# A change to a kernel

A Trainium2 kernel in raw Bass. Each change is traced through the code before it is run; then its result is given, and at the end why.

## The kernel

This version passes the check below. Parts that the changes do not touch are left out, as marked.

~~~python
import itertools
from contextlib import ExitStack, contextmanager
import numpy as np
import concourse.bass as bass
from concourse import mybir
P = 128
F32 = mybir.dt.float32
I32 = mybir.dt.int32
ALU = mybir.AluOpType
ACT = mybir.ActivationFunctionType
AXX = mybir.AxisListType.X
BIG = 1e30
EPS = 1e-5
OFF_TABLE = 65536.0
STEPS = 6
class Stage:
    count = 0
    def __init__(self, nc):
        self.nc, self.sems, self.ctx = nc, [], ExitStack()
# ... lines 20 to 23 left out
    def sb(self, name, shape, dt=F32, n=None):
        if n is None:
            return self.ctx.enter_context(self.nc.sbuf_tensor(self.tag + name, shape, dt))
        return [self.ctx.enter_context(self.nc.sbuf_tensor(f"{self.tag}{name}{i}", shape, dt)) for i in range(n)]
    def ps(self, name, n):
        return [self.ctx.enter_context(self.nc.psum_tensor(f"{self.tag}{name}{i}", [P, 512], F32)) for i in range(n)]
    def sem(self, name, n=None):
        got = [self.nc.alloc_semaphore(self.tag + (name if n is None else f"{name}{i}")) for i in range(n or 1)]
        self.sems += got
        return got[0] if n is None else got
# ... lines 34 to 38 left out
def upto(sems, u, j, back=0, inc=1):
    n = len(sems)
    assert back <= n
    return sems[(u - back) % n], (j + 1 if u >= back else j + 0) * inc
class Chain:
    def __init__(self, eng, sem, per=None, turn=0):
        self.eng, self.sem, self.per = eng, sem, per
        self.base, self.k = (0 if per is None else turn * per), 0
# ... lines 47 to 49 left out
    def wait(self):
        self.eng.wait_ge(self.sem, self.base + self.k)
    def close(self):
        assert self.k == self.per, (self.k, self.per)
def heads(ap, h):
    return ap.rearrange("p (h j) -> p h j", h=h)
def col(ap, t):
    return ap[:, bass.ds(t, 1)]
def tile_of(tab, t):
    return tab[bass.ds(t, 1)].rearrange("o p d -> (o p) d")
class Net:
    def __init__(self, nc, a, ctx, edge_ctx):
        self.nc, self.a = nc, a
        self.N, self.D = a["x"].shape
        self.T = T = a["key_rows"].shape[0]
        self.R = R = T * P
        self.H, self.DE = 8, a["edge_attr_t"].shape[0]
        D, H = self.D, self.H
        self.C = C = D // P
        assert T % 4 == 0 and T <= P and C == 2 and self.N < OFF_TABLE
# ... lines 70 to 76 stand in the diff
        self.msg = dram("msg", [T, P, D])
        self.x3 = dram("x3", [T, P, D])
        self.h = dram("h", [2 * R, D])
        self.h2 = dram("h2", [2 * R, D])
        self.eq_tab = dram("eq_tab", [T, P, P])
        self.ends = dram("ends", [T, 2, D])
        self.rep = dram("rep", [self.N, 1], I32)
        sb = lambda name, shape, dt=F32: ctx.enter_context(nc.sbuf_tensor(name, shape, dt))
# ... lines 85 to 89 left out
        self.c12 = sb("c12", [P, D])
        self.col_names = ["b1", "bm1", "b_in"]
        self.cols = sb("cols", [P, 3, C])
        self.ident = sb("ident", [P, P])
        self.ones = sb("ones", [P, P])
        self.neg_half = sb("neg_half", [P, 8])
        self.index = sb("index", [P, T, 4], I32)
        self.upper = sb("upper", [T, T])
        self.table_row = sb("table_row", [P, T], I32)
# ... lines 99 to 104 stand in the diff
        self.w1x = sb("w1x", [P, C, D + 2 * H])
        self.w1s = sb("w1s", [P, C, D + H])
        self.w2 = sb("w2", [P, C, D])
        self.w_qv = sb("w_qv", [P, C, 2 * D])
        self.w_k = sb("w_k", [P, C, D])
# ... lines 110 to 114 left out
        self.att2 = sb("att2", [P, 2, D])
# ... lines 116 to 132 left out
        self.dots2 = sb("dots2", [P, 3, T])
        self.b1_dot = sb("b1_dot", [P, 1])
        self.scores = sb("scores", [P, 3 * H, T])
        self.passed = nc.alloc_semaphore("waits_passed")
def hold(net, eng, sem, value):
    eng.wait_ge(sem, value)
    eng.sem_inc(net.passed, 1)
class Segments:
    def __init__(self, net, st):
        T, H = net.T, net.H
        self.net, self.T = net, T
# ... lines 144 to 146 left out
        self.ends = st.sb("seg_ends", [T, 2, H])
        self.cross = st.sb("seg_cross", [T, 2, H])
        self.ask = st.sem("seg_ask")
        self.got = st.sem("seg_got")
        self.bank = st.ps("seg_bank", 4)
        self.asked = 0
        self.given = 0
    def cross_pe(self, pe, n, is_max):
        T, net, nc, bank = self.T, self.net, self.net.nc, self.bank
# ... lines 156 to 173 left out
        T, net, nc, m = self.T, self.net, self.net.nc, n * P
        V = nc.vector
# ... lines 176 to 196 left out
        T, net, nc, m = self.T, self.net, self.net.nc, n * P
        V = nc.vector
# ... lines 199 to 227 left out
def setup(net):
    nc, a, T, D, H, C, N, R = net.nc, net.a, net.T, net.D, net.H, net.C, net.N, net.R
    with Stage(nc) as st:
        key_in_i = st.sb("key_in_i", [P, T], I32)
        key_int = st.sb("key_int", [T, P + 1], I32)
# ... lines 233 to 247 left out
        loaded = st.sem("loaded")
# ... lines 249 to 258 left out
        chain = st.sem("dve_chain")
# ... lines 260 to 266 left out
        bank = st.ps("setup_bank", 4)
        block = st.ctx.enter_context(nc.Block())
# ... lines 269 to 282 left out
        def _(sp):
            with nc.allow_non_contiguous_dma("three biases as columns, once"):
                for dst, src in loads:
                    sp.dma_start(dst, src).then_inc(loaded, 16)
# ... lines 287 to 335 left out
        def _(act):
            act.wait_ge(transposed, 1)
            for m in range(C):
                mv = nc.scalar.activation(w1t[:, m, :], bank[m][:, 0:D], ACT.Copy)
            mv.then_inc(w1t_ready, 1)
            act.wait_ge(transposed, 2)
            for c in range(C):
                mv = nc.scalar.activation(net.w12[:, c, :], bank[2 + c][:, 0:D], ACT.Copy)
            mv.then_inc(w12_ready, 1)
        @block.vector
        def _(dve):
# ... lines 347 to 380 left out
            for k in range(2):
# ... lines 382 to 387 left out
                V.tensor_copy(net.att2[:, k, :], bank[1][:, 0:D]).then_inc(v_used, 1)
            dve.wait_ge(v_used, 2)
            ch.wait()
            ch(V.tensor_tensor(prod[:], net.att2[:, 0, :], net.att2[:, 1, :], ALU.add))
            ch.wait()
            ch(V.tensor_tensor(prod[:], prod[:], net.bc["b1"][:], ALU.mult))
            ch.wait()
# ... lines 395 to 400 stand in the diff
            ch(V.tensor_copy(pos_row[:], pos_row_i[:]))
            ch.wait()
            ch(V.tensor_scalar(diag[:, 0, :], net.ident[0:T, 0:T], key[:, 1:2], None, ALU.mult))
            ch(V.tensor_scalar(diag[:, 1, :], net.ident[0:T, 0:T], key[:, P - 1:P], None, ALU.mult))
            ch.wait()
            dve.sem_inc(diag_ready, 1)
            same = heads(net.same[:], H)
            ch(V.tensor_tensor(same[:, :, 2:P], key[:, 2:P].unsqueeze(1).broadcast_to([T, H, P - 2]),
                               key[:, 1:P - 1].unsqueeze(1).broadcast_to([T, H, P - 2]), ALU.is_equal))
# ... lines 410 to 454 left out
def ln_stats(net, dve, chain, j, S, ready, parts, var, slots=None):
    V = net.nc.vector
    slots = range(len(chain)) if slots is None else slots
# ... lines 458 to 474 left out
def dev_shift(net, gp, s, n, dev, shift, value):
    inv_dev(net, s, n).then_inc(dev, 1)
    hold(net, gp, dev, value)
    net.nc.gpsimd.tensor_tensor(s[:, 12:12 + n], s[:, 8:8 + n], s[:, 20:20 + n], ALU.mult).then_inc(shift, 1)
def normed_act(net, out, x, s, i):
    return net.nc.scalar.activation(out, x, ACT.Identity, bias=s[:, 12 + i:13 + i], scale=s[:, 20 + i:21 + i])
# ... lines 481 to 491 left out
def rows2(net, tab, t, i):
    return tab[bass.ds(t * P + i * net.R, P), :]
def keys_of(net, t):
    return net.a["key_out"][bass.ds(t, 1), :].broadcast_to([P, P])
def gather(net, out, table, index):
    return net.nc.gpsimd.indirect_dma_start(out, None, table, bass.IndirectOffsetOnAxis(index, 0))
class Unmet:
    G, POWERS, POWERED = 2, 4, 8
    def __init__(self, net, ctx, tag, units):
        nc = net.nc
        self.net, self.nc, self.D, self.C, self.N, self.tag, self.ctx = net, nc, net.D, net.C, net.N, tag, ctx
        self.rows = self.G * P
        self.units = units
        G, C, D = self.G, net.C, net.D
        self.U = self.sb("u", [P, G, D], 2)
# ... lines 507 to 510 left out
        self.S = self.sb("small", [P, 48], 2)
        self.projected, self.u_ready, self.var1_ready, self.scales_in, self.scaled = (
            self.sem(n) for n in ("projected", "u_ready", "var1_ready", "scales_in", "scaled"))
# ... lines 514 to 518 left out
    def sb(self, name, shape, n=None):
        if n is None:
            return self.ctx.enter_context(self.nc.sbuf_tensor(f"{self.tag}_{name}", shape, F32))
        return [self.ctx.enter_context(self.nc.sbuf_tensor(f"{self.tag}_{name}{i}", shape, F32)) for i in range(n)]
    def sem(self, name):
        return self.nc.alloc_semaphore(f"{self.tag}_{name}")
# ... lines 525 to 528 left out
    def past(eng, sem, value):
        if not isinstance(value, int) or value > 0:
            eng.wait_ge(sem, value)
    def transpose(self, pe, j, u):
        pe.wait_ge(self.x3_ready, j * 2 + (u + 1))
        self.past(pe, self.x3t_ready, j * 2 + u)
        for c in range(self.C):
            for g in range(self.G):
                mm = self.nc.tensor.transpose(self.tp[:, (2 * c + g) * P:(2 * c + g + 1) * P], self.X3[u][:, g, c * P:(c + 1) * P], self.net.ident[:])
        mm.then_inc(self.x3t_made, 1)
# ... lines 539 to 554 left out
        V, s = self.nc.vector, self.S[u]
# ... lines 556 to 559 left out
        V = self.nc.vector
        ch = Chain(dve, self.z_chain, 6, j * 2 + u)
# ... lines 562 to 570 left out
        V, s = self.nc.vector, self.S[u]
# ... lines 572 to 599 left out
        G, C, D = self.G, net.C, net.D
        self.XT = self.sb("xt", [P, C, G * P], 2)
# ... lines 602 to 604 left out
        self.stored = [self.sem(f"stored{u}") for u in range(2)]
# ... lines 606 to 609 left out
        self.pr, self.tp, self.hd, self.op = pr, tp, hd, op
# ... lines 611 to 614 left out
    def load(self, sp, j, u):
        self.past(sp, self.projected, j * 2 + (u - 1))
        row = self.first_row(j, u)
        sp.dma_start(self.XT[u][:], self.net.a["x_t"][:, bass.ds(row, self.rows)].rearrange("(c p) n -> p c n", p=P)).then_inc(self.xt_in[u], 16)
    def store(self, sp, j, u):
        sp.wait_ge(self.o_ready, j * 2 + (u + 1))
        if isinstance(j, int) and 2 * j + u == self.units - 1:
            sp.wait_ge(self.stored[1 - u], (j + 1) * 16)
        row = self.first_row(j, u)
        sp.dma_start(self.net.a["out"][bass.ds(row, self.rows), :].rearrange("(g p) d -> p g d", p=P), self.W[u][:]).then_inc(self.stored[u], 16)
# ... lines 625 to 669 left out
        V = self.nc.vector
# ... lines 671 to 749 left out
class Sources(Unmet):
    POWERS, POWERED = 6, 44
    def __init__(self, net, ctx):
        super().__init__(net, ctx, "s", net.T // 2)
        G, D = self.G, net.D
# ... lines 755 to 759 left out
        self.x1_out, self.x2_out, self.h_out = ([self.sem(f"{n}_stored{u}") for u in range(2)] for n in ("x1", "x2", "h"))
# ... lines 761 to 763 left out
        self.tp, self.hh = tp, hh
# ... lines 765 to 775 left out
        net, D = self.net, self.D
# ... lines 777 to 801 left out
        V, s = self.nc.vector, self.S[u]
# ... lines 803 to 806 left out
def project1(net):
    nc, a, D, C, T, H, R = net.nc, net.a, net.D, net.C, net.T, net.H, net.R
    NX, NH, AHEAD = 6, 4, 4
    with Stage(nc) as st:
        src = Sources(net, st.ctx)
        X = st.sb("a_x", [P, 2, D], n=NX)
        XT = st.sb("a_xt", [P, 4, P], n=2)
# ... lines 814 to 816 left out
        EQ = st.sb("a_equal", [P, P], n=NH)
        KI = st.sb("a_key_in", [P, T])
        got, k_in, hs_out, hd_out, eq_out = (st.sem(f"a_{n}", m) for n, m in (
            ("gathered", NX), ("keys_loaded", NH), ("hs_stored", NH), ("hd_stored", NH), ("equal_stored", NH)))
        tp_made, xt_ready, projected_d, projected_s, projected, hs_ready, hd_ready, eq_made, ki_ready = (st.sem(f"a_{n}") for n in (
            "transposed", "xt_ready", "projected_d", "projected_s", "projected", "hs_ready", "hd_ready", "equal_made", "key_in_ready"))
        hds, hss = (st.ps(f"a_ps_{n}", 2) for n in ("d", "s"))
        tps, prs = st.ps("a_ps", 2)
        src.banks(*st.ps("a_ps_rows", 2))
        TURNS = src.units + 5
        past = src.past
        block = st.ctx.enter_context(nc.Block())
# ... lines 829 to 863 left out
            def get(t):
                if t < T:
                    past(gp, tp_made, t - NX + 1)
                    for i in range(2):
                        gather(net, X[t % NX][:, i, :], a["x"], net.index[:, t, i:i + 1]).then_inc(got[t % NX], 16)
# ... lines 869 to 958 left out
            def equal(t):
                if t < T:
                    dve.wait_ge(k_in[t % NH], 16 * (t // NH + 1))
                    past(dve, eq_out[t % NH], 16 * (t // NH))
                    V.tensor_scalar(EQ[t % NH][:], KO[t % NH][:], KI[:, t:t + 1], None, ALU.is_equal).then_inc(eq_made, 1)
# ... lines 964 to 985 left out
def softmax(net, layer):
    nc, T, H = net.nc, net.T, net.H
# ... lines 988 to 990 left out
    with Stage(nc) as st:
        L = st.sb("sm_logits", [T, H * P])
        S = st.sb("sm_own", [T, H * P])
# ... lines 994 to 996 left out
        bank = st.ps("sm_bank", 4)
        rows_ready, rows_moved, exp_ask, exp_done, w_ready, cols_ready, chain = (st.sem(f"sm_{x}") for x in (
            "rows_ready", "rows_moved", "exp_ask", "exp_done", "weights_ready", "cols_ready", "dve_chain"))
        reps_out = st.sem("sm_reps_stored")
        srcs = [(L, h) for h in range(n)] + ([(S, h) for h in range(n)] if own else [])
        block = st.ctx.enter_context(nc.Block())
# ... lines 1003 to 1046 left out
        def _(dve):
# ... lines 1048 to 1083 left out
                ch(V.tensor_scalar(W[:, 0:m], W[:, 0:m], 1e-16, None, ALU.add))
            else:
                ch(V.tensor_scalar(W[:, 0:m], W[:, 0:m], 1e-16, None, ALU.max))
            ch.wait()
            ch(V.reciprocal(W[:, 0:m], W[:, 0:m]))
            ch.wait()
# ... lines 1090 to 1095 stand in the diff
            @block.gpsimd
            def _(gp):
                for t in range(T):
                    nc.gpsimd.indirect_dma_start(net.rep, bass.IndirectOffsetOnAxis(net.index[:, t, 2:3], 0), net.index[:, t, 3:4], None,
                                                 bounds_check=net.N - 1, oob_is_err=False).then_inc(reps_out, 16)
                gp.wait_ge(reps_out, 16 * T)
class Tiles:
    def __init__(self, net, st, n):
        self.net, self.n, self.w = net, n, net.D // 2
        self.keys = st.sb("keys_out", [P, P], I32, n=n)
        self.eq = st.sb("equal", [P, P], n=n)
        self.msg = st.sb("messages", [P, net.D], n=n)
        assert n * self.w <= 512
        self.pair = st.ctx.enter_context(net.nc.psum_tensor(st.tag + "sum_banks", [P, 2, 512], F32))
        self.summed = [st.sem(f"summed_{s}_", n) for s in range(2)]
        self.msg_ready = [st.sem(f"msg_ready_{s}_", n) for s in range(2)]
        self.first_carry = st.sem("first_carry")
    def half(self, s, u, rows=P):
        return self.pair[0:rows, s, u * self.w:(u + 1) * self.w]
    def total(self, u):
        return self.pair[:, :, u * self.w:(u + 1) * self.w]
    def halves(self, ap):
        return ap.rearrange("p (s w) -> p s w", s=2)
    def start(self, dve):
        for s in range(2):
            self.net.nc.vector.memset(self.half(s, self.n - 1, 1), 0.0).then_inc(self.first_carry, 1)
        dve.wait_ge(self.first_carry, 2)
    def equal(self, dve, u, j):
        net = self.net
        dve.wait_ge(*upto(self.summed[1], u, j, back=self.n))
        return net.nc.vector.tensor_scalar(self.eq[u][:], self.keys[u][:], col(net.key_in, j * self.n + u), None, ALU.is_equal)
    def carry(self, dve, u, j):
        for s in range(2):
            dve.wait_ge(*upto(self.summed[s], u, j, back=1))
            self.net.nc.vector.tensor_copy(self.msg[u][0:1, s * self.w:(s + 1) * self.w],
                                           self.half(s, (u - 1) % self.n, 1)).then_inc(self.msg_ready[s][u], 1)
    def sum_pe(self, pe, u, j):
        for s in range(2):
            pe.wait_ge(*upto(self.msg_ready[s], u, j))
            self.net.nc.tensor.matmul(self.half(s, u), self.eq[u][:], self.msg[u][:, s * self.w:(s + 1) * self.w],
                                      start=True, stop=True).then_inc(self.summed[s][u], 1)
def following(n, j, u):
    return (j, u + 1) if u + 1 < n else (j + 1, 0)
def turns_ahead(eng, turns, first, turn):
    first(0)
    with eng.Fori(0, turns - 1) as j:
        turn(j, True)
    turn(turns - 1, False)
def weighted(net, out, x, k, n, t):
    return net.nc.vector.tensor_tensor(heads(out, n), heads(x, n),
                                       net.scores[:, k:k + n, bass.ds(t, 1)].broadcast_to([P, n, net.D // n]), ALU.mult)
def gat1(net):
    nc, a, D, T, H = net.nc, net.a, net.D, net.T, net.H
    U, TURNS = 4, T // 4
    with Stage(nc) as st:
        ti = Tiles(net, st, n=U)
        X = st.sb("b_x", [P, 2, D], n=U)
        A = st.sb("b_own", [P, D], n=U)
        O = st.sb("b_out", [P, D], n=U)
        J = st.sb("b_junk", [P, 2, D], n=U)
        d2 = st.sb("b_dots", [P, 2], n=U)
        x_in, k_in, wx, aux, o_dst, dots, done, stored = (st.sem(f"b_{n}", U) for n in (
            "x_loaded", "keys_loaded", "weighted", "own_weighted", "out_ready", "dots_ready", "tile_done", "stored"))
        is_dst = st.sb("b_is_dst", [P, T])
        behind = st.sb("b_behind", [P, T])
        reps_in, rows = st.sem("b_reps_loaded"), st.sem("b_rows_chain")
        block = st.ctx.enter_context(nc.Block())
        @block.gpsimd
        def _(gp):
            for t in range(T):
                gather(net, net.rep_i[:, t:t + 1], net.rep, net.index[:, t, 0:1]).then_inc(reps_in, 16)
        @block.sync
        def _(sp):
            def load(j, u):
                sp.wait_ge(*upto(aux, u, j, back=U))
                sp.dma_start(X[u][:, 0, :], rows2(net, net.out1, j * U + u, 1)).then_inc(x_in[u], 16)
                sp.dma_start(X[u][:, 1, :], tile_of(net.proj_dst, j * U + u)).then_inc(x_in[u], 16)
                sp.dma_start(ti.keys[u][:], keys_of(net, j * U + u)).then_inc(k_in[u], 16)
# ... lines 1174 to 1185 left out
        def _(pe):
            with pe.Fori(0, TURNS) as j:
                for u in range(U):
                    ti.sum_pe(pe, u, j)
        @block.vector
        def _(dve):
            V = nc.vector
            ti.start(dve)
            def messages(j):
# ... lines 1195 to 1204 left out
            def turn(j, more):
                dve.wait_ge(*upto(ti.summed[1], U - 1, j))
                for u in range(U):
                    dve.wait_ge(*upto(aux, u, j))
                    dve.wait_ge(*upto(stored, u, j, back=U, inc=16))
                    V.tensor_tensor(ti.halves(O[u][:]), ti.total(u), ti.halves(A[u][:]), ALU.add).then_inc(o_dst[u], 1)
                if more:
                    messages(j + 1)
                for u in range(U):
# ... lines 1214 to 1218 left out
                    dve.wait_ge(*upto(dots, u, j, inc=2))
                    V.tensor_copy(net.dots2[:, 1:3, bass.ds(t, 1)], d2[u][:].unsqueeze(2)).then_inc(done[u], 1)
# ... lines 1221 to 1224 left out
            ch(V.tensor_scalar(behind[:], net.pos[:], float(net.R), None, ALU.add))
# ... lines 1226 to 1229 left out
            ch.wait()
            ch(V.tensor_tensor(net.src_rep[:], net.src_rep[:], is_dst[:], ALU.mult))
            ch.wait()
            ch(V.tensor_tensor(net.src_rep[:], net.src_rep[:], behind[:], ALU.add))
            ch.wait()
# ... lines 1235 to 1386 stand in the diff
    with Stage(nc) as st:
        X = st.sb("e_x", [P, 2, D], n=U)
        I = st.sb("e_i", [P, 2], I32, n=U)
        XT = st.sb("e_xt", [P, 4, P], n=2)
        KV = st.sb("e_k", [P, D], n=2)
        QK = st.sb("e_qk", [P, D], n=2)
        QV = st.sb("e_qv", [P, 2, D], n=2)
        bias = st.sb("e_bias", [P, 3, D])
        bias_in = st.sem("e_bias_loaded")
        biased = st.sem("e_biased", U)
        idx, got, tp, xt, pr, kv, qk, sc, stored = (st.sem(f"e_{n}", U) for n in (
            "index_ready", "gathered", "transposed", "xt_ready", "projected", "kv_ready", "product_ready", "scored", "stored"))
        tps, qvs, kps = (st.ps(f"e_ps_{n}", 2) for n in ("t", "qv", "k"))
        block = st.ctx.enter_context(nc.Block())
        @block.sync
        def _(sp):
            for k, name in enumerate(("bq", "bv", "bk")):
                sp.dma_start(bias[:, k, :], net.a[name].partition_broadcast(P)).then_inc(bias_in, 16)
            with sp.Fori(0, TURNS) as j:
                for u in range(U):
                    sp.wait_ge(*upto(biased, u, j, inc=2))
                    sp.dma_start(tile_of(net.v_edge, j * U + u), QV[u % 2][:, 1, :]).then_inc(stored[u], 16)
            for u in range(U):
                sp.wait_ge(stored[u], 16 * TURNS)
# ... lines 1411 to 1421 left out
        def _(pe):
# ... lines 1423 to 1429 left out
            def project(j, u):
# ... lines 1431 to 1439 left out
            def turn(j, more):
                for u in range(U):
                    if more or u + 1 < U:
                        transposes(*following(U, j, u))
                    project(j, u)
# ... lines 1445 to 1447 left out
            def move(j, u):
                b = u % 2
                act.wait_ge(*upto(tp, u, j))
                act.wait_ge(*upto(pr, u, j, back=2))
                nc.scalar.activation(XT[b][:].rearrange("p k e -> p (k e)"), tps[b][:, :], ACT.Copy).then_inc(xt[u], 1)
# ... lines 1453 to 1457 left out
            def turn(j, more):
                for u in range(U):
                    if more or u + 1 < U:
                        move(*following(U, j, u))
                    keys_values(j, u)
# ... lines 1463 to 1482 left out
def attend(net):
    nc, D, T, H = net.nc, net.D, net.T, net.H
    U, TURNS = 4, T // 4
    with Stage(nc) as st:
        ti = Tiles(net, st, n=U)
        VE = st.sb("f_v", [P, D], n=U)
        X = st.sb("f_x", [P, D], n=U)
        Y = st.sb("f_y", [P, D], n=U)
        O = st.sb("f_o", [P, D], n=U)
        S = st.sb("f_small", [P, 64], n=U)
        x_in, wx, y_ready, var, dev, x2_ready, stored, chain = (st.sem(f"f_{n}", U) for n in (
            "loaded", "weighted", "y_ready", "var_ready", "dev_ready", "x2_ready", "stored", "dve_chain"))
        shift = st.sem("f_shift_ready", U)
        m_in = st.sem("f_messages_loaded", U)
        block = st.ctx.enter_context(nc.Block())
        @block.sync
        def _(sp):
            def load(j, u):
                t = j * U + u
                hold(net, sp, *upto(ti.summed[1], u, j, back=U))
                sp.dma_start(VE[u][:], tile_of(net.v_edge, t)).then_inc(m_in[u], 16)
                sp.dma_start(ti.keys[u][:], keys_of(net, t)).then_inc(m_in[u], 16)
            def load_x(j, u):
                t = j * U + u
                hold(net, sp, *upto(y_ready, u, j, back=U))
                sp.dma_start(X[u][:], rows2(net, net.x1, t, 0)).then_inc(x_in[u], 16)
# ... lines 1509 to 1524 left out
        def _(gp):
            with gp.Fori(0, TURNS) as j:
                for u in range(U):
                    hold(net, gp, *upto(var, u, j))
                    dev_shift(net, gp, S[u], 1, dev[u], shift[u], upto(dev, u, j)[1])
        @block.tensor
        def _(pe):
            with pe.Fori(0, TURNS) as j:
                for u in range(U):
                    ti.sum_pe(pe, u, j)
# ... lines 1535 to 1555 left out
def mlp(net):
    nc, a, D, C, T, R, DE = net.nc, net.a, net.D, net.C, net.T, net.R, net.DE
    G, NB = 2, 3
    N = T // G
    with Stage(nc) as st:
        X = st.sb("g_x", [P, G, D], n=NB)
        A = st.sb("g_attr", [DE + 1, G * P], n=NB)
        EQ = st.sb("g_equal", [P, G, P], n=NB)
        X2 = st.sb("g_x2", [P, G, D], n=NB)
        XT = st.sb("g_xt", [P, C, G * P], n=2)
        RL = st.sb("g_relu", [P, C, G * P])
# ... lines 1567 to 1569 left out
        Y = st.sb("g_y", [P, G, D], n=2)
        B = st.sb("g_x2_biased", [P, G, D], n=2)
        Z = st.sb("g_z", [P, G, D], n=2)
# ... lines 1573 to 1576 left out
        S = st.sb("g_small", [P, 48], n=2)
        EF = st.sb("g_ends", [T, 2, D])
        bias = st.sb("g_bias", [P, 2, D])
        got, attr_in, eq_in, x2_in = (st.sem(f"g_{n}", NB) for n in ("gathered", "attr_loaded", "eq_loaded", "x2_loaded"))
        ends_out, x3_out, h_out = (st.sem(f"g_{n}", 2) for n in ("ends_stored", "x3_stored", "h_stored"))
# ... lines 1582 to 1590 left out
        def rows(k):
            return (P, G) if k < N else (T, 1)
# ... lines 1593 to 1607 left out
            def store_ends(k):
                if 0 <= k < N:
                    sp.wait_ge(y_ready, k + 1)
                    sp.dma_start(net.ends[k * G:(k + 1) * G, :, :].rearrange("g r d -> r g d"), Y[k % 2][0:2, :, :]).then_inc(ends_out[k % 2], 16)
# ... lines 1612 to 1908 left out
def diffuse(net):
    nc, D, T, R = net.nc, net.D, net.T, net.R
    tabs = [net.h, net.h2]
    NM, NY, AHEAD, CHUNK = 10, 5, 8, 10
# ... lines 1913 to 1941 left out
            def store(s, t):
                q = s * T + t
                sp.wait_ge(added, nth(s, t))
                sp.dma_start(tabs[(s + 1) % 2][t * P:(t + 1) * P, :], Y[q % NY][:]).then_inc(stored[q % NY], 16)
# ... lines 1946 to 2053 left out
def output(net, tab):
    nc, a, D, C, T, N = net.nc, net.a, net.D, net.C, net.T, net.N
    U, TURNS = 4, T // 4
    with Stage(nc) as st:
# ... lines 2058 to 2063 left out
        S = st.sb("j_small", [P, 64], n=U)
# ... lines 2065 to 2078 left out
        def _(gp):
            with gp.Fori(0, TURNS) as j:
# ... lines 2081 to 2083 left out
                for u in range(U):
# ... lines 2085 to 2088 left out
                    nc.gpsimd.indirect_dma_start(a["out"], bass.IndirectOffsetOnAxis(I[u][:], 0), O[u][:], None,
                                                 bounds_check=N - 1, oob_is_err=False).then_inc(stored[u], 16)
# ... lines 2091 to 2093 left out
        def _(pe):
            with pe.Fori(0, TURNS) as j:
# ... lines 2096 to 2101 left out
                for u in range(U):
# ... lines 2103 to 2106 left out
                    mm.then_inc(pr[u], 1)
        @block.scalar
        def _(act):
            with act.Fori(0, TURNS) as j:
                for u in range(U):
                    act.wait_ge(*upto(tp, u, j))
                    act.wait_ge(*upto(pr, u, j, back=U))
                    nc.scalar.activation(XT[u][:].rearrange("p k e -> p (k e)"), tps[u][:, 0:D], ACT.Copy).then_inc(xt[u], 1)
        @block.vector
        def _(dve):
            V = nc.vector
            with dve.Fori(0, TURNS) as j:
                for u in range(U):
                    dve.wait_ge(*upto(x_in, u, j, inc=16))
                    V.tensor_tensor(X[u][:], X[u][:], net.bc["b_out"][:], ALU.add).then_inc(xb[u], 1)
                for u in range(U):
                    dve.wait_ge(*upto(pr, u, j))
                    dve.wait_ge(*upto(xb, u, j))
                    V.tensor_tensor(Y[u][:], prs[u][:, 0:D], X[u][:], ALU.add).then_inc(y_ready[u], 1)
                ln_stats(net, dve, chain, j, S, lambda u: dve.wait_ge(*upto(y_ready, u, j)), lambda u: [Y[u][:]], var)
                for u in range(U):
                    dve.wait_ge(*upto(dev, u, j))
                    dve.wait_ge(*upto(stored, u, j, back=U, inc=16))
                    normed(net, O[u][:], Y[u][:], S[u], 0).then_inc(o_ready[u], 1)
def build(nc, a):
    with ExitStack() as ctx:
        with ExitStack() as edge_ctx:
            net = Net(nc, a, ctx, edge_ctx)
            setup(net)
# ... lines 2136 to 2144 stand in the diff
            mlp(net)
        tab = diffuse(net)
        output(net, tab)
def layouts(x, src, dst, edge_attr):
    N, E = x.shape[0], src.shape[0]
# ... lines 2150 to 2152 left out
    tiles = lambda v, fill: np.concatenate([v, np.full(pad, fill, v.dtype)]).reshape(T, P - 1)
    key = tiles(dst, N)
# ... lines 2155 to 2157 left out
    index = np.stack([slot(tiles(src, 0)).T, slot(tiles(dst, 0)).T], axis=2)
# ... lines 2159 to 2194 left out
~~~

## The check

Each version is built for the chip and then run in the instruction-level simulator with its race detector on. The run must end, and the outputs must be finite and agree with the reference within bounds. A version can fail by a data race, a semaphore race, a deadlock, NaN or inf, wrong values, a read of memory that it has not written, or a refusal by the build. The simulator fills memory that was never written with NaN and refuses most reads of bytes that still belong to an earlier tile.

## Change 1, to the kernel above

~~~diff
--- before.py
+++ after.py
@@ -70,7 +70,6 @@
         dram = lambda name, shape, dt=F32: nc.dram_tensor(name, shape, dt).ap()
         self.proj_dst = dram("proj_dst", [T, P, D])
         self.out1 = dram("out1", [2 * R, D])
-        self.out1_src = dram("out1_src", [T, P, D])
         self.x1 = dram("x1", [2 * R, D])
         self.v_edge = dram("v_edge", [T, P, D])
         self.x2 = dram("x2", [2 * R, D])
@@ -99,6 +98,7 @@
         self.inv_deg = sb("inv_deg", [P, T])
         self.bound_row = sb("bound_row", [T, 1], I32)
         self.first_row = sb("first_row", [T, 1], I32)
+        self.bound_node = sb("bound_node", [T, 1], I32)
         self.real = sb("real", [P, 1])
         sb = lambda name, shape, dt=F32: edge_ctx.enter_context(nc.sbuf_tensor(name, shape, dt))
         self.bc.update({n: sb(f"{n}_bc", [P, D]) for n in self.bc_names[3:]})
@@ -395,6 +395,7 @@
             ch(V.tensor_reduce(net.b1_dot[:], prod[:], AXX, ALU.add))
             ch(V.tensor_copy(net.key_in[:], key_in_i[:]))
             ch(V.tensor_copy(key[:], key_int[:]))
+            ch(V.tensor_copy(net.bound_node[:], key_int[:, 1:2]))
             ch(V.tensor_copy(net.pos[:], pos_i[:]))
             ch(V.tensor_copy(net.index[:, :, 3], pos_i[:]))
             ch(V.tensor_scalar(net.real[:], net.ident[:, 0:1], -1.0, 1.0, ALU.mult, ALU.add))
@@ -1090,6 +1091,8 @@
             ch(V.tensor_tensor(L[:, 0:m], L[:, 0:m], W[:, 0:m], ALU.mult))
             if own:
                 ch(V.tensor_tensor(S[:, 0:m], S[:, 0:m], W[:, 0:m], ALU.mult))
+                ch.wait()
+                ch(V.memset(heads(S[:, 0:m], n)[:, :, 0:1], 0.0))
             ch.wait()
             dve.sem_inc(w_ready, 1)
         if layer == 1:
@@ -1235,152 +1238,223 @@
             ch(V.tensor_copy(net.table_row[:], net.src_rep[:]))
 def gather_out1(net):
     nc, D, T = net.nc, net.D, net.T
-    NX = 10
+    CHUNK = 10
     with Stage(nc) as st:
-        X = st.sb("c_x", [P, D], n=NX)
         J = st.sb("c_junk", [P, D], n=2)
-        got, out = st.sem("c_gathered", NX), st.sem("c_spilled", NX)
+        got = st.sem("c_gathered", T // CHUNK)
         dot = st.sem("c_dot_ready")
+        assert T % CHUNK == 0
         past = Unmet.past
+        block = st.ctx.enter_context(nc.Block())
+        @block.gpsimd
+        def _(gp):
+            for t in range(T):
+                past(gp, dot, t - CHUNK + 1)
+                gather(net, net.out1_src[:, t, :], net.out1, net.table_row[:, t:t + 1]).then_inc(got[t % CHUNK], 16)
+        @block.vector
+        def _(dve):
+            for t in range(T):
+                dve.wait_ge(got[t % CHUNK], 16 * (t // CHUNK + 1))
+                past(dve, dot, t - 1)
+                nc.vector.tensor_tensor_reduce(J[t % 2][:], net.out1_src[:, t, :], net.att2[:, 0, :], 1.0, 0.0, ALU.mult, ALU.add,
+                                               net.dots2[:, 0, t:t + 1]).then_inc(dot, 1)
+def gat2(net):
+    nc, a, D, C, T, R = net.nc, net.a, net.D, net.C, net.T, net.R
+    G, NB = 2, 3
+    N = T // G
+    with Stage(nc) as st:
+        EQ = st.sb("d_equal", [P, G, P], n=NB)
+        O = st.sb("d_out1", [P, G, D], n=NB)
+        X = st.sb("d_x", [P, G, D], n=NB)
+        A = st.sb("d_agg", [P, G, D], n=2)
+        XT = st.sb("d_xt", [P, C, G * P], n=2)
+        Y = st.sb("d_y", [P, G, D], n=3)
+        S = st.sb("d_small", [P, 32], n=2)
+        EF = st.sb("d_ends", [T, 2, D])
+        eq_in, o_in, x_in = (st.sem(f"d_{n}", NB) for n in ("eq_loaded", "out1_loaded", "x_gathered"))
+        ends_out, stored = (st.sem(f"d_{n}", m) for n, m in (("ends_stored", 2), ("x1_stored", 3)))
+        (ends_in, scattered, cleared, weighted_ready, summed, agg_ready, b_ready, tp_made, xt_ready, projected, y_ready, chain, var, dev, shift, x1_ready) = (
+            st.sem(f"d_{n}") for n in ("ends_loaded", "scattered", "x_cleared", "weighted", "summed", "agg_ready", "x_biased", "transposed", "xt_ready",
+                                       "projected", "y_ready", "dve_chain", "var_ready", "dev_ready", "shift_ready", "x1_ready"))
+        sums, tps, prs = (st.ps(f"d_ps_{n}", 2) for n in ("sums", "t", "p"))
+        TURNS = N + 5
+        past = Unmet.past
+        tiles = lambda tab, k: tab[k * G * P:(k + 1) * G * P, :].rearrange("(g p) d -> p g d", p=P)
+        two = lambda bank: bank[:, :].rearrange("p (g d) -> p g d", g=G)
+        def rows(k):
+            return (P, G) if k < N else (T, 1)
         block = st.ctx.enter_context(nc.Block())
         @block.sync
         def _(sp):
-            for t in range(T):
-                sp.wait_ge(got[t % NX], 16 * (t // NX + 1))
-                sp.dma_start(net.out1_src[t, :, :], X[t % NX][:]).then_inc(out[t % NX], 16)
-            for n in range(NX):
-                sp.wait_ge(out[n], 16 * (T // NX))
+            def load(k):
+                if k < N:
+                    past(sp, summed, k - NB + 1)
+                    sp.dma_start(EQ[k % NB][:], net.eq_tab[k * G:(k + 1) * G, :, :].rearrange("g p e -> p g e")).then_inc(eq_in[k % NB], 16)
+                    past(sp, agg_ready, k - NB + 1)
+                    sp.dma_start(O[k % NB][:], tiles(net.out1, k)).then_inc(o_in[k % NB], 16)
+            def store_ends(k):
+                if 0 <= k < N:
+                    sp.wait_ge(agg_ready, k + 1)
+                    sp.dma_start(net.ends[k * G:(k + 1) * G, :, :].rearrange("g r d -> r g d"), A[k % 2][0:2, :, :]).then_inc(ends_out[k % 2], 16)
+            def store(k):
+                if 0 <= k < N:
+                    sp.wait_ge(x1_ready, k + 1)
+                    sp.dma_start(tiles(net.x1, k), Y[k % 3][:]).then_inc(stored[k % 3], 16)
+            for k in range(2):
+                load(k)
+            for i in range(TURNS):
+                load(i + 2)
+                store_ends(i - 1)
+                if i == N:
+                    for u in range(2):
+                        sp.wait_ge(ends_out[u], 16 * (N // 2))
+                    sp.dma_start(EF[:], net.ends[:, :, :]).then_inc(ends_in, 16)
+                store(i - 4)
         @block.gpsimd
         def _(gp):
-            for t in range(T):
-                past(gp, dot, t - NX + 1)
-                past(gp, out[t % NX], 16 * (t // NX))
-                gather(net, X[t % NX][:], net.out1, net.table_row[:, t:t + 1]).then_inc(got[t % NX], 16)
-        @block.vector
-        def _(dve):
-            for t in range(T):
-                dve.wait_ge(got[t % NX], 16 * (t // NX + 1))
-                past(dve, dot, t - 1)
-                nc.vector.tensor_tensor_reduce(J[t % 2][:], X[t % NX][:], net.att2[:, 0, :], 1.0, 0.0, ALU.mult, ALU.add,
-                                               net.dots2[:, 0, t:t + 1]).then_inc(dot, 1)
-def gat2(net):
-    nc, a, D, C, T = net.nc, net.a, net.D, net.C, net.T
-    U, TURNS = 4, T // 4
-    with Stage(nc) as st:
-        ti = Tiles(net, st, n=U)
-        XS = st.sb("d_src", [P, D], n=U)
-        X = st.sb("d_x", [P, D], n=U)
-        I = st.sb("d_i", [P, 1], I32, n=U)
-        O = st.sb("d_out1", [P, D], n=U)
-        A = st.sb("d_agg", [P, D], n=U)
-        XT = st.sb("d_xt", [P, C, P], n=U)
-        Y = st.sb("d_y", [P, D], n=U)
-        S = st.sb("d_small", [P, 64], n=U)
-        x_in, xb, wx, agg, tp, xt, pr, y_ready, var, dev, x1_ready, stored, chain = (st.sem(f"d_{n}", U) for n in (
-            "loaded", "x_biased", "weighted", "agg_ready", "transposed", "xt_ready", "projected", "y_ready", "var_ready", "dev_ready",
-            "x1_ready", "stored", "dve_chain"))
-        tps, prs = (st.ps(f"d_ps_{n}", 2) for n in ("t", "p"))
-        shift = st.sem("d_shift_ready", U)
-        m_in = st.sem("d_messages_loaded", U)
-        idx, o_in = st.sem("d_index_ready", U), st.sem("d_out1_loaded", U)
-        block = st.ctx.enter_context(nc.Block())
-        @block.sync
-        def _(sp):
-            def load(j, u):
-                t = j * U + u
-                hold(net, sp, *upto(ti.summed[1], u, j, back=U))
-                sp.dma_start(XS[u][:], tile_of(net.out1_src, t)).then_inc(m_in[u], 16)
-                sp.dma_start(ti.keys[u][:], keys_of(net, t)).then_inc(m_in[u], 16)
-            def load_x(j, u):
-                t = j * U + u
-                hold(net, sp, *upto(agg, u, j, back=U))
-                sp.dma_start(O[u][:], rows2(net, net.out1, t, 0)).then_inc(o_in[u], 16)
-            with sp.Fori(0, TURNS) as j:
-                for part in (load, load_x):
-                    for u in range(U):
-                        part(j, u)
-        @block.gpsimd
-        def _(gp):
-            with gp.Fori(0, TURNS) as j:
-                for u in range(U):
-                    hold(net, gp, *upto(y_ready, u, j, back=U))
-                    nc.gpsimd.tensor_copy(I[u][:], net.index[:, bass.ds(j * U + u, 1), 1]).then_inc(idx[u], 1)
-                    hold(net, gp, *upto(idx, u, j))
-                    gather(net, X[u][:], a["x"], I[u][:]).then_inc(x_in[u], 16)
-                for u in range(U):
-                    hold(net, gp, *upto(x_in, u, j, inc=16))
-                    nc.gpsimd.tensor_tensor(X[u][:], X[u][:], net.c12[:], ALU.add).then_inc(xb[u], 1)
-                for u in range(U):
-                    hold(net, gp, *upto(var, u, j))
-                    dev_shift(net, gp, S[u], 1, dev[u], shift[u], upto(dev, u, j)[1])
+            def get(k):
+                if k <= N:
+                    past(gp, y_ready, k - NB + 1)
+                if k < N:
+                    for g in range(G):
+                        t = k * G + g
+                        gather(net, X[k % NB][:, g, :], a["x"], net.index[:, t, 1:2]).then_inc(x_in[k % NB], 16)
+                if k == N:
+                    nc.gpsimd.memset(X[k % NB][0:T, 0, :], 0.0).then_inc(cleared, 1)
+                    gp.wait_ge(cleared, 1)
+                    nc.gpsimd.indirect_dma_start(X[k % NB][0:T, 0, :], None, a["x"], bass.IndirectOffsetOnAxis(net.bound_node[:, 0:1], 0),
+                                                 bounds_check=net.N - 1, oob_is_err=False).then_inc(x_in[k % NB], 16)
+            def power(k):
+                if 0 <= k <= N:
+                    p, w = rows(k)
+                    s = S[k % 2]
+                    gp.wait_ge(var, k + 1)
+                    nc.gpsimd.tensor_tensor(s[0:p, 20:20 + w], s[0:p, 16:16 + w], net.neg_half[0:p, 0:w], ALU.pow).then_inc(dev, 1)
+                    gp.wait_ge(dev, k + 1)
+                    nc.gpsimd.tensor_tensor(s[0:p, 22:22 + w], s[0:p, 18:18 + w], s[0:p, 20:20 + w], ALU.mult).then_inc(shift, 1)
+            for k in range(2):
+                get(k)
+            for i in range(TURNS):
+                power(i - 3)
+                get(i + 2)
+            gp.wait_ge(x1_ready, N + 1)
+            for u in range(3):
+                gp.wait_ge(stored[u], 16 * len(range(u, N, 3)))
+            for k, index in enumerate((net.bound_row, net.first_row)):
+                nc.gpsimd.indirect_dma_start(net.x1, bass.IndirectOffsetOnAxis(index[:, 0:1], 0), Y[N % 3][0:T, 0, :], None,
+                                             bounds_check=2 * R - 1, oob_is_err=False).then_inc(scattered, 16)
+                gp.wait_ge(scattered, 16 * (k + 1))
         @block.tensor
         def _(pe):
-            def sums(j):
-                for u in range(U):
-                    ti.sum_pe(pe, u, j)
-            def turn(j, more):
-                for u in range(U):
-                    transposes(j, u)
-                    if u:
-                        project(j, u - 1)
-                project(j, U - 1)
-                if more:
-                    sums(j + 1)
-            def transposes(j, u):
-                pe.wait_ge(*upto(agg, u, j))
-                pe.wait_ge(*upto(xt, u, j, back=2))
-                for c in range(C):
-                    mm = nc.tensor.transpose(tps[u % 2][:, c * P:(c + 1) * P], A[u][:, c * P:(c + 1) * P], net.ident[:])
-                mm.then_inc(tp[u], 1)
-            def project(j, u):
-                pe.wait_ge(*upto(xt, u, j))
-                pe.wait_ge(*upto(y_ready, u, j, back=2))
-                for c in range(C):
-                    mm = nc.tensor.matmul(prs[u % 2][:, 0:D], XT[u][:, c, :], net.w2[:, c, :], start=c == 0, stop=c == C - 1)
-                mm.then_inc(pr[u], 1)
-            turns_ahead(pe, TURNS, sums, turn)
+            def total(k):
+                if k <= N:
+                    past(pe, agg_ready, k - 1)
+                    if k == N:
+                        pe.wait_ge(ends_in, 16)
+                        nc.tensor.matmul(sums[k % 2][0:T, 0:D], net.upper[:], EF[:, 0, :], start=True, stop=True).then_inc(summed, 1)
+                    else:
+                        pe.wait_ge(weighted_ready, k + 1)
+                        for g in range(G):
+                            mm = nc.tensor.matmul(sums[k % 2][:, g * D:(g + 1) * D], EQ[k % NB][:, g, :], net.out1_src[:, k * G + g, :], start=True, stop=True)
+                        mm.then_inc(summed, 1)
+            def transposes(k):
+                if 0 <= k <= N:
+                    p, w = rows(k)
+                    pe.wait_ge(agg_ready, k + 1)
+                    past(pe, xt_ready, k - 1)
+                    for c in range(C):
+                        for g in range(w):
+                            mm = nc.tensor.transpose(tps[k % 2][:, (c * G + g) * P:(c * G + g) * P + p], A[k % 2][0:p, g, c * P:(c + 1) * P], net.ident[0:p, 0:p])
+                    mm.then_inc(tp_made, 1)
+            def project(k):
+                if 0 <= k <= N:
+                    p, w = rows(k)
+                    pe.wait_ge(xt_ready, k + 1)
+                    past(pe, y_ready, k - 1)
+                    for g in range(w):
+                        for c in range(C):
+                            mm = nc.tensor.matmul(prs[k % 2][0:p, g * D:(g + 1) * D], XT[k % 2][:, c, g * P:g * P + p], net.w2[:, c, :], start=c == 0, stop=c == C - 1)
+                    mm.then_inc(projected, 1)
+            for i in range(TURNS):
+                transposes(i - 1)
+                project(i - 2)
+                total(i)
         @block.scalar
         def _(act):
-            with act.Fori(0, TURNS) as j:
-                for u in range(U):
-                    act.wait_ge(*upto(tp, u, j))
-                    act.wait_ge(*upto(pr, u, j, back=U))
-                    nc.scalar.activation(XT[u][:].rearrange("p k e -> p (k e)"), tps[u % 2][:, 0:D], ACT.Copy).then_inc(xt[u], 1)
-                for u in range(U):
-                    act.wait_ge(*upto(shift, u, j))
-                    normed_act(net, Y[u][:], Y[u][:], S[u], 0).then_inc(x1_ready[u], 1)
-                    act.wait_ge(*upto(x1_ready, u, j))
-                    act.dma_start(rows2(net, net.x1, j * U + u, 0), Y[u][:]).then_inc(stored[u], 16)
-            for u in range(U):
-                act.wait_ge(stored[u], 16 * TURNS)
+            def move(k):
+                if 0 <= k <= N:
+                    act.wait_ge(tp_made, k + 1)
+                    past(act, projected, k - 1)
+                    e = G * P if k < N else T
+                    bank = tps[k % 2][:, :].rearrange("p (c e) -> p c e", c=C)
+                    nc.scalar.activation(XT[k % 2][:, :, 0:e], bank[:, :, 0:e], ACT.Copy).then_inc(xt_ready, 1)
+            def norm(k):
+                if 0 <= k <= N:
+                    p, w = rows(k)
+                    act.wait_ge(shift, k + 1)
+                    for g in range(w):
+                        mv = nc.scalar.activation(Y[k % 3][0:p, g, :], Y[k % 3][0:p, g, :], ACT.Identity, bias=S[k % 2][0:p, 22 + g:23 + g],
+                                                  scale=S[k % 2][0:p, 20 + g:21 + g])
+                    mv.then_inc(x1_ready, 1)
+            for i in range(TURNS):
+                move(i - 1)
+                norm(i - 4)
         @block.vector
         def _(dve):
             V = nc.vector
-            ti.start(dve)
-            def messages(j):
-                for u in range(U):
-                    t = j * U + u
-                    dve.wait_ge(*upto(m_in, u, j, inc=32))
-                    ti.equal(dve, u, j)
-                    weighted(net, ti.msg[u][:], XS[u][:], 0, 1, t).then_inc(wx[u], 1)
-                    dve.wait_ge(*upto(wx, u, j))
-                    ti.carry(dve, u, j)
-            def turn(j, more):
-                dve.wait_ge(*upto(ti.summed[1], U - 1, j))
-                for u in range(U):
-                    dve.wait_ge(*upto(o_in, u, j, inc=16))
-                    dve.wait_ge(*upto(tp, u, j, back=U))
-                    t = j * U + u
-                    V.scalar_tensor_tensor(ti.halves(A[u][:]), ti.halves(O[u][:]), net.scores[:, 1, bass.ds(t, 1)], ti.total(u), ALU.mult, ALU.add).then_inc(agg[u], 1)
-                for u in range(U):
-                    dve.wait_ge(*upto(pr, u, j))
-                    dve.wait_ge(*upto(xb, u, j))
-                    dve.wait_ge(*upto(stored, u, j, back=U, inc=16))
-                    V.tensor_tensor(Y[u][:], prs[u % 2][:, 0:D], X[u][:], ALU.add).then_inc(y_ready[u], 1)
-                    ln_stats(net, dve, chain, j, S, lambda u: dve.wait_ge(*upto(y_ready, u, j)), lambda u: [Y[u][:]], var, slots=[u])
-                if more:
-                    messages(j + 1)
-            turns_ahead(dve, TURNS, messages, turn)
+            def weigh(k):
+                if k < N:
+                    dve.wait_ge(eq_in[k % NB], 16 * (k // NB + 1))
+                    for g in range(G):
+                        t = k * G + g
+                        wt = V.tensor_scalar(EQ[k % NB][:, g, :], EQ[k % NB][:, g, :], net.scores[:, 0, t:t + 1], None, ALU.mult)
+                    wt.then_inc(weighted_ready, 1)
+            def aggregate(k):
+                if 0 <= k <= N:
+                    dve.wait_ge(summed, k + 1)
+                    past(dve, tp_made, k - 1)
+                    past(dve, ends_out[k % 2], 16 * (k // 2))
+                    if k == N:
+                        V.tensor_tensor(A[k % 2][0:T, 0, :], sums[k % 2][0:T, 0:D], EF[:, 1, :], ALU.add).then_inc(agg_ready, 1)
+                    else:
+                        dve.wait_ge(o_in[k % NB], 16 * (k // NB + 1))
+                        for g in range(G):
+                            t = k * G + g
+                            ag = V.scalar_tensor_tensor(A[k % 2][:, g, :], O[k % NB][:, g, :], net.scores[:, 1, t:t + 1], sums[k % 2][:, g * D:(g + 1) * D],
+                                                        ALU.mult, ALU.add)
+                        ag.then_inc(agg_ready, 1)
+            def bias(k):
+                if 0 <= k <= N:
+                    p, w = rows(k)
+                    dve.wait_ge(x_in[k % NB], 32 * (k // NB + 1) if k < N else 32 * (N // NB) + 16)
+                    V.tensor_tensor(X[k % NB][0:p, 0:w, :], X[k % NB][0:p, 0:w, :], net.c12[0:p, :].unsqueeze(1).broadcast_to([p, w, D]),
+                                    ALU.add).then_inc(b_ready, 1)
+            def join(k):
+                if 0 <= k <= N:
+                    p, w = rows(k)
+                    s, y = S[k % 2], Y[k % 3]
+                    ch = Chain(dve, chain, 2 * w + 1, 0)
+                    ch.base = k * (2 * G + 1)
+                    dve.wait_ge(projected, k + 1)
+                    dve.wait_ge(b_ready, k + 1)
+                    past(dve, stored[k % 3], 16 * (k // 3))
+                    V.tensor_tensor(y[0:p, 0:w, :], two(prs[k % 2])[0:p, 0:w, :], X[k % NB][0:p, 0:w, :], ALU.add).then_inc(y_ready, 1)
+                    dve.wait_ge(y_ready, k + 1)
+                    past(dve, x1_ready, k - 1)
+                    for g in range(w):
+                        ch(V.bn_stats(s[0:p, 6 * g:6 * g + 6], y[0:p, g, :]))
+                    ch.wait()
+                    for g in range(w):
+                        ch(V.bn_aggr(s[0:p, 12 + 2 * g:14 + 2 * g], s[0:p, 6 * g:6 * g + 6]))
+                    ch.wait()
+                    ch(V.tensor_scalar(s[0:p, 18:18 + w], s[0:p, 12:12 + 2 * w:2], -1.0, None, ALU.mult))
+                    V.tensor_scalar(s[0:p, 16:16 + w], s[0:p, 13:13 + 2 * w:2][:, 0:w], EPS, None, ALU.add).then_inc(var, 1)
+                    ch.close()
+            for i in range(TURNS):
+                weigh(i)
+                aggregate(i - 1)
+                bias(i - 2)
+                join(i - 3)
 def project_qkv(net):
     nc, D, C, T, H = net.nc, net.D, net.C, net.T, net.H
     U, TURNS = 4, T // 4
@@ -2136,9 +2210,10 @@
             project1(net)
             softmax(net, 1)
             gat1(net)
-            gather_out1(net)
-            softmax(net, 2)
-            gat2(net)
+            with nc.sbuf_tensor("out1_src", [P, net.T, net.D], F32) as net.out1_src:
+                gather_out1(net)
+                softmax(net, 2)
+                gat2(net)
             project_qkv(net)
             softmax(net, 3)
             attend(net)
~~~

### Trace

1. Hunks in order.
   - `Net` drops the DRAM tensor `out1_src` and adds `bound_node` [T,1] I32.
   - `setup` copies `key_int[:, 1:2]` into it.
   - `softmax` with `own` zeroes slot 0 of every head of `S`.
   - `gather_out1` gathers straight into SBUF `net.out1_src[:, t, :]`; `got` now has `T // CHUNK` semaphores, and `X`, `out` and the spill are gone.
   - `gat2` is rewritten with groups of two tiles, `eq_tab`, `ends`, and a boundary unit k=N. It uses six PSUM banks and slots modulo 2 and 3.
   - `build` scopes an SBUF `out1_src` [P,T,D] around three stages.

2. `bound_node`: the source `key_int` is the one read by the copy to `key` just before, so it is loaded. Values stay below 65536, exact in the Vector engine's fp32. The destination is in `ctx`, so it lives through `gat2`. Every use of DRAM `out1_src` printed in the old version was in the two rewritten functions. The name is set by `with ... as net.out1_src` before `gather_out1`.

3. The memset in `softmax`: is it ordered against the multiply on the same bytes? `ch.wait()` stands between, and another `ch.wait()` precedes `sem_inc(w_ready, 1)`. The own score of partition 0 becomes 0, so row 0 of `A` holds only the tile's partial sum. That is what `ends[..., 0, :]` needs. Row 1 keeps its own term, counted once through `EF[:, 1, :]`.

4. `gather_out1`: `got = st.sem("c_gathered", T // CHUNK)` but the index is `t % CHUNK`, 0 to 9. Is the list long enough? The asserts give T a multiple of 4 and of 10, at most 128: 20, 40, 60, 80, 100 or 120. With T=100 there are ten semaphores, with 120 twelve, and all indices exist. With T=80 there are eight, and `got[8]` would raise while building. The value of T comes from `layouts` and inputs that are left out, so this stays an open risk.
   Values: t=0 waits 16 on got[0]; t=10 is issued after dot>=1, so tile 0 has been consumed; its wait is 32. One DMA per semaphore is in flight. The last tile of T=100 waits 160 on got[9]. `J` is reused after dot>=t-1.

5. Space: `out1_src` takes T KiB per partition, 100 KiB at T=100. The printed `gat2` buffers are EQ 3, O 6, X 6, A 4, XT 4, Y 6, EF 2 KiB and a little. The persistent total has left-out lines, so it cannot be formed; about 208 KiB is usable, and T=100 appears to leave room.

6. Sync loads. k=0,1 go unguarded; k=3 needs summed>=1 and agg_ready>=1, which frees EQ[0] and O[0]. The middle load k needs k-2 of both, the completed users of slot k-3. Stores: `A[k % 2]` is rewritten only after `ends_out[k % 2] >= 16*(k//2)` and tp_made>=k-1. N=T/2 is even, so both `ends_out` reach 16*(N//2) before `EF` is read. At N=50 that is 400 each.

7. PE and `sums`. total(0) waits weighted_ready 1; total(2) waits agg_ready 1, so bank 0 has been read by aggregate(0). Unit N waits `ends_in`, which follows store_ends(N-1), which needs agg_ready N. PE's total(N-1) came a turn earlier, so there is no cycle. The two `start=True` groups in one bank use disjoint columns and are each finished before the next begins. By the Trainium skill's PSUM page, a start clears bits and not data. In `project`, g=0 ends its c=0,1 pair before g=1 starts.
   `tps` waits xt_ready k-1, `prs` waits y_ready k-1, so the same-bank reader has finished in each case.

8. Cross-engine cycles. GpSimd turn i runs power(i-3), then get(i+2), which waits y_ready>=i, meaning join(i-1). That join waits x1_ready>=i-2, meaning norm(i-3), fed by power(i-3) already issued. At turn 3, power(0) needs join(0), the Vector engine's turn 3; join(0) needs projected 1 from PE turn 2. weigh(3) needs the EQ load of load(3), with summed>=1, from PE turn 0. The last: get(N) happens in turn N-2 and bias(N) in turn N+2. The queue orders close.

9. X slot counts. For k<N the wait is `32 * (k // NB + 1)`. At N=50, slot 2 saw k=2,...,47, sixteen uses, 512, and the bound gather adds 16: 528 = 32*(50//3)+16. The DMA for out-of-range node N leaves zeros from the memset, ordered by `gp.wait_ge(cleared, 1)`. The memset waits y_ready>=N-2, so join(N-3) has left the slot.

10. Statistics. For w=2: stats in 0:12, aggregates in 12:16, var columns 13 and 15, variance plus EPS in 16:18, negated mean in 18:20, power in 20:22, shift in 22:24, all inside 32. For w=1 the slices start at 0, 12, 13, 16, 18, 20 and 22. The chain count is 2+2+1=5 per unit, base 5k; the last is 1+1+1=3 with base 5N. S[k%2] is rewritten after x1_ready>=k-1, so norm(k-2) and its GpSimd producers are done.
    The negated mean is signalled on `chain`, while GpSimd waits `var`, incremented by the following Vector instruction. The Trainium skill calls that queue strict FIFO, with a next op starting after the pipe empties, so the later completion covers the earlier one.

11. Y and scatter. join(k) waits stored[k%3] at 16*(k//3); before the scatters GpSimd waits x1_ready N+1 and every `stored` in full, then waits each scatter. So tile stores cannot overwrite boundary rows, nor race with them.

12. Slot 0 of the messages: the old `carry` overwrote row 0 of the message. Now row 0 of EQ must be zero and `scores[0, 0, t]` finite. The makers of `KI` and `L` are left out; `mlp` uses the same `eq_tab` with the same `ends` and boundary scheme, which is consistent with a zero row. Which rows later stages read for a node that crosses tiles, and `bound_row` and `first_row`, are also set in left-out lines.

13. Operands: GpSimd touches only SBUF. The Vector engine takes at most one PSUM input per instruction. The boundary transpose uses `ident[0:p, 0:p]` with output [128,T], and `move` copies exactly 0:T, which `project` reads.

14. Weighing: no ordering or value fault is found in the printed pipeline. The riskiest new access is the boundary scatter into `net.x1`, closed by the waits on all three `stored`. The one possible failure is the short `got` list at T=80 or below, a build refusal that would be met first. The modulus matched to T//CHUNK is coherent at T=100 or 120. The forecast is a pass, with that risk held open.

Verdict before the run: it passes the check (chance of passing: 64 in 100).

### Result

The version passed the check. It also gave the right result on a Trainium2 chip.

## Why change 1 passed

A near version failed with a semaphore race:

~~~text
SemaphoreRace: DVE (I-9777) waits for semaphore $124 s5_c_gathered0 >= 16, which can be met by Pool (I-9476) (incremented it to 16) and also by Pool (I-9506) (incremented it to 32): on hardware the wait may pass after either.
~~~

From that version to this one:

~~~diff
--- before.py
+++ after.py
@@ -1250,4 +1250,5 @@
         def _(gp):
             for t in range(T):
+                past(gp, dot, t - CHUNK + 1)
                 gather(net, net.out1_src[:, t, :], net.out1, net.table_row[:, t:t + 1]).then_inc(got[t % CHUNK], 16)
         @block.vector
~~~

The easiest place to break was `gather_out1`. Each tile now has its own place in `net.out1_src`, so no buffer reuse forces the gathers to hold back. The semaphores are still reused: tiles 0 and 10 both increment `got[0]`.

The kept line is `past(gp, dot, t - CHUNK + 1)`. Gather 10 is issued only at `dot` >= 1. The reduce of tile 0 makes that increment, and it stands behind the Vector engine's `wait_ge(got[0], 16)`. In general gather t needs the reduce of tile t-10, so each slot has one gather in flight.

The near version lacked only this line. Its message shows the result: the wait on `s5_c_gathered0 >= 16` could be met by I-9476 (to 16) or I-9506 (to 32). These are likely gathers 0 and 10; the message does not name the tiles.

The rule comes from the message. The Trainium skill's DMA page supports it: with two DMAs in flight on one semaphore, early completions of the second can fill the first one's count. The near version on a chip: not run.

The trace in hindsight. The forecast was right. Step 4 decided it: "t=10 is issued after dot>=1", "One DMA per semaphore is in flight". It treated that as buffer consumption more than as the semaphore's protection, and step 14 ranked the boundary scatter as riskiest instead.

Step 10 is false in "with a next op starting after the pipe empties": the Trainium skill's VectorE page says an op that is not held starts earlier, and that the DRAIN is no data-visibility fence. Only the strict queue order stands; the pass shows the checker accepts the `var` wait.

The build's success settles step 4's doubt: `got[9]` must exist, so T is 100 or 120. The pass also settles the space doubt of step 5 and step 12's doubts for this input. Steps 4, 5 and 12 rested on left-out lines.

To carry over. When a change gives every DMA its own destination but still rotates a few completion semaphores, and the consumer waits for each DMA's count rather than for the total of those in flight, check that each reuse of a semaphore is issued only after the consumer has passed its wait for the previous DMA on it, or after that DMA's own increments have been waited for.
